# A change to a kernel

A Trainium2 kernel in raw Bass. Each change is traced through the code before it is run; then its result is given, and at the end why.

## The inputs

The reference program's inputs, by name, type and shape:

~~~text
L0_attn_x: float32 [4, 1024, 128]
L0_attn_W_Q: float32 [512, 128]
L0_attn_W_K: float32 [512, 128]
L0_attn_W_V: float32 [512, 128]
L0_attn_W_g_w: float32 [512, 128]
L0_attn_W_g_b: float32 [512]
L0_attn_W_O: float32 [128, 512]
L0_attn_decay_log: float32 [8]
L0_ffn_router_w: float32 [8, 128]
L0_ffn_w1: float32 [8, 256, 128]
L0_ffn_w2: float32 [8, 128, 256]
L1_attn_norm_w: float32 [128]
L1_attn_Win: float32 [128, 256]
L1_attn_b_in: float32 [256]
L1_attn_conv_w: float32 [256, 1, 4]
L1_attn_conv_b: float32 [256]
L1_attn_A: float32 [256, 16, 16]
L1_attn_Bm: float32 [256, 16, 1]
L1_attn_Cm: float32 [256, 1, 16]
L1_attn_Wout: float32 [256, 128]
L1_attn_b_out: float32 [128]
L1_ffn_router_w: float32 [128, 8]
L1_ffn_w1: float32 [8, 128, 512]
L1_ffn_b1: float32 [8, 512]
L1_ffn_w2: float32 [8, 512, 128]
L1_ffn_b2: float32 [8, 128]
L1_ffn_sw1: float32 [128, 512]
L1_ffn_sb1: float32 [512]
L1_ffn_sw2: float32 [512, 128]
L1_ffn_sb2: float32 [128]
~~~

## The kernel

This version passes the check below. Parts that the changes do not touch are left out, as marked.

~~~python
from contextlib import ExitStack
import numpy as np
import concourse.bass as bass
from concourse import mybir
F32 = mybir.dt.float32
U32 = mybir.dt.uint32
ALU = mybir.AluOpType
ACT = mybir.ActivationFunctionType
AX = mybir.AxisListType
P = 128
BATCH, SEQ, D = 4, 1024, 128
CHUNKS = SEQ // P
WIDE = BATCH * P
HEADS, DK = 8, 64
HD = HEADS * DK
PAIRS = HEADS // 2
# ... lines 17 to 19 left out
def at(i, per_turn, k):
    return i * per_turn + k
def wide(ap, n=BATCH):
    return ap.rearrange("p (b f) -> p b f", b=n)
class Scope:
    def __init__(self, nc, ctx, name):
        self.nc, self.ctx, self.name = nc, ctx, name
    def sb(self, name, cols, parts=P):
        return self.ctx.enter_context(self.nc.sbuf_tensor(f"{self.name}_{name}", [parts, cols], F32))
    def bank(self, name):
        return self.ctx.enter_context(self.nc.psum_tensor(f"{self.name}_{name}", [P, 512], F32))
    def sem(self, name):
        return self.ctx.enter_context(self.nc.semaphore(f"{self.name}_{name}"))
TILES = BATCH * CHUNKS
# ... lines 34 to 37 left out
GROUP = 2 * P
ROW = D + 1
NOWHERE = 4.0 * BATCH * SEQ
REGION = BATCH * SEQ
SORTED_ROWS = EXPERTS * REGION + GROUP
TAGGED = D + 2
CHOICES = 2 * BATCH
BLOCKS = 2 * BATCH * SEQ // GROUP + EXPERTS
# ... lines 46 to 48 left out
WEIGHED, SUMS_READ, PLACED = 3, 6, 13
class Statistics:
# ... lines 51 to 54 left out
    def of_chunk(self, dve, xs, i):
        for b in range(BATCH):
            last = dve.bn_stats(self.stats[:, bass.ds(i * 6 * BATCH + 6 * b, 6)], xs[:, bass.ds(i * WIDE + b * P, P)])
        return last
class Front:
    def __init__(self, S, ident, of, turns=2):
# ... lines 61 to 91 left out
    def normalize(self, dve, xs, i, k):
        for b in range(BATCH):
            last = dve.tensor_scalar(self.xn[k][:, b * P:(b + 1) * P], xs[:, bass.ds(i * WIDE + b * P, P)],
                                     self.of.mean[:, bass.ds(i * BATCH + b, 1)], self.of.rstd[:, bass.ds(i * BATCH + b, 1)],
# ... lines 96 to 105 left out
class BlockTable:
    def __init__(self, nc, ctx):
        self.first_row, self.weights_at = (ctx.enter_context(nc.sbuf_tensor(f"blocks_{n}", [P, TABLE], U32))
                                           for n in ("first_row", "weights_at"))
def attention_phase(nc, xs, of, x, wq, wk, wv, wg, bg, wo, decay_all, decay_pair, ident_d, lag_d, causal_d, tpos_d, left_d,
                    queue, results, coming, sorting, table, sorted_rows, router, rank, before,
                    powers):
    with ExitStack() as ctx:
        S = Scope(nc, ctx, "attn")
# ... lines 115 to 124 left out
        grid, over = S.sb("grid", REGION // GROUP), S.sb("over", EXPERTS * REGION // GROUP)
# ... lines 126 to 128 left out
        slot, last_slot = (ctx.enter_context(nc.sbuf_tensor(f"attn_{n}", [P, CHOICES], U32)) for n in ("slot", "last_slot"))
# ... lines 130 to 148 left out
        y, yT = [S.sb(f"y{k}", WIDE) for k in range(2)], S.sb("yT", PAIRS * WIDE)
        proj = [S.bank(f"proj{k}") for k in range(2)]
        score = ctx.enter_context(nc.psum_tensor("attn_score", [P, 1024], F32))
        av = ctx.enter_context(nc.psum_tensor("attn_av", [P, 1024], F32))
        front = Front(S, ident, of, 1)
        turn, stp = front.turn[0], S.bank("stp")
        names = ("decays taken squared power sort powed sort_cols sort_mm put sent sorted region_cleared loaded coming_in tables_in first_in x_loaded stat tables gmul xT proj "
                 "zeroed exp phi gate v ktr kd qd score a av den rden y stp state ytr yT out res").split()
# ... lines 157 to 170 left out
        by_expert = lambda t: t[:, :].rearrange("p (e b) -> p e b", e=EXPERTS)
        by_token = lambda t: t[:, :].rearrange("p (e b) -> p b e", e=EXPERTS)
        LG, WITHIN, TOTALS = (slice(384 + k * 32, 416 + k * 32) for k in range(3))
        all_regions = sorted_rows[0:EXPERTS * REGION, :].rearrange("(e c p r) f -> c p e (r f)", e=EXPERTS, c=CHUNKS, p=P)
        NTABLES, NWEIGHTS = 8, 5
        LAST = CHUNKS - 1
        def of_pair(t, p):
# ... lines 178 to 184 stand in the diff
                if c == 1:
                    sp.wait_ge(s["loaded"], 16 * NWEIGHTS)
                sp.dma_start(xs[:, c * WIDE:(c + 1) * WIDE].rearrange("p (b f) -> p b f", b=BATCH),
                             x_view[:, c]).then_inc(s["x_loaded" if c else "first_in"], 16)
            for dst, src in coming:
                sp.dma_start(dst[:, :], src).then_inc(s["coming_in"], 16)
            sp.wait_ge(s["zeroed"], 5)
            sp.dma_start(sorted_rows[EXPERTS * REGION:, :].rearrange("(p r) f -> p (r f)", p=P),
# ... lines 193 to 203 left out
        @block.scalar
        def _(act):
# ... lines 206 to 218 left out
            def evacuated(i, p, first=False):
                for k in range(2):
                    act.wait_ge(s["proj"], at(i, 16, 4 * p + k + 1))
                    if not first:
                        act.wait_ge(s["phi"], at(i, 8, 2 * p + k - 1))
                    act.activation(e[k][:, :], proj[k][:, :], ACT.Exp)
                    act.activation(r[k][:, :], proj[k][:, :], ACT.Relu).then_inc(s["exp"], 1)
                act.wait_ge(s["proj"], at(i, 16, 4 * p + 3))
                act.activation(v4[:, :, 2 * p:2 * p + 2, 0:DK],
                               proj[0][:, :].rearrange("p (b h j) -> p b h j", b=BATCH, h=2), ACT.Copy
                               ).then_inc(s["v"], 1)
                act.wait_ge(s["proj"], at(i, 16, 4 * p + 4))
                act.activation(of_pair(gate, p), proj[1][:, :], ACT.Tanh, bias=half_bg[:, p:p + 1],
# ... lines 232 to 240 left out
            def rows_of(j):
                act.wait_ge(s["sort"], at(j, SORT_STEPS, SHIFTED))
                act.wait_ge(s["taken"], at(j, 3, 1))
                for b in range(BATCH):
                    last_row = act.activation(xr[:, b * P:(b + 1) * P], xs[:, bass.ds(j * WIDE + b * P, P)], ACT.Identity,
                                              bias=shift[:, b:b + 1], scale=gain[:, b:b + 1])
                last_row.then_inc(s["sort_cols"], 1)
            def sorted_columns(j):
                act.wait_ge(s["sort_mm"], at(j, 3, 1))
                act.activation(xrT[:, :], turn[:, :], ACT.Copy).then_inc(s["sort_cols"], 1)
            def spread(j):
                act.wait_ge(s["sort"], at(j, SORT_STEPS, SORT_STEPS))
                act.activation(odds[:, :], apart[:, :], ACT.Exp).then_inc(s["sort_cols"], 1)
# ... lines 254 to 262 left out
            def step(i, p, last=False, sorts=True, weighs=True):
                if not last:
                    weighted_keys(i, p)
                if p == 2 and sorts:
                    rows_of(i - 1)
# ... lines 268 to 271 left out
                if p == 2 and sorts:
                    sorted_columns(i - 1)
                if p == 0 and weighs:
                    spread(i - 2)
# ... lines 276 to 286 left out
            evacuated(0, 0, first=True)
# ... lines 288 to 294 left out
                step(1, p)
            step(2, 0)
            with act.Fori(0, LAST - 3) as k:
                for p in range(1, PAIRS):
                    step(k + 2, p)
                step(k + 3, 0)
            for p in range(1, PAIRS):
                step(LAST - 1, p)
# ... lines 303 to 315 stand in the diff
            front.inverse_deviation(pool, (slice(0, BATCH),))
            pool.memset(zero[:, :], 0.0).then_inc(s["zeroed"], 1)
            pool.memset(empty[:, :], NOWHERE).then_inc(s["zeroed"], 1)
            pool.wait_ge(s["zeroed"], 2)
            pool.memset(empty[:, :].rearrange("p (r f) -> p r f", f=ROW)[:, :, 0:D], 0.0).then_inc(s["zeroed"], 1)
            pool.memset(vacant[:, :], NOWHERE).then_inc(s["zeroed"], 1)
            pool.wait_ge(s["zeroed"], 4)
            pool.memset(rows4(vacant)[:, :, 0:D], 0.0).then_inc(s["zeroed"], 1)
# ... lines 324 to 333 left out
            pool.sem_inc(s["taken"], 1)
            pool.sem_inc(s["sent"], 1)
            pool.wait_ge(s["tables"], NSETUP)
            def deviations(j):
                pool.wait_ge(s["sort"], at(j, SORT_STEPS, DEVIATING))
                pool.sem_inc(front.held, 1)
                pool.tensor_tensor(of.rstd[:, bass.ds(j * BATCH, BATCH)], of.vpe[:, bass.ds(j * BATCH, BATCH)],
                                   of.mhalf[:, 0:BATCH], ALU.pow).then_inc(s["powed"], 1)
            def rows_kept(j, copies=sent_rows):
# ... lines 343 to 346 left out
                pool.wait_ge(s["put"], at(j, PLACED, WEIGHED))
                pool.sem_inc(front.held, 1)
                for k in range(2):
                    pool.tensor_copy(rows4(copies[k])[:, :, D:TAGGED], tag3[:, k * BATCH:(k + 1) * BATCH]
                                     ).then_inc(s["taken"], 1)
                pool.wait_ge(s["taken"], at(j, 3, 3))
                pool.sem_inc(front.held, 1)
                pool.tensor_scalar(ids, ids, float(P), None, ALU.add).then_inc(s["taken"], 1)
            def sent_off(j, which, copies=sent_rows, slots=slot):
                pool.wait_ge(s["put"], at(j, PLACED, PLACED))
                pool.wait_ge(s["region_cleared"], at(j, 16, 32))
                pool.sem_inc(front.held, 1)
                for n in which:
                    k, b = divmod(n, BATCH)
                    pool.indirect_dma_start(sorted_rows, bass.IndirectOffsetOnAxis(slots[:, n:n + 1], 0),
# ... lines 362 to 387 left out
            front.power(pool, 1, bass.ds(BATCH, BATCH))
# ... lines 389 to 409 left out
                step(LAST - 1, p)
            for p in range(PAIRS):
                step(LAST, p, True)
            sent_off(LAST - 2, range(6, 8))
            landed(LAST - 2)
            deviations(LAST)
            rows_kept(LAST - 1)
            sent_off(LAST - 1, range(8))
            rows_kept(LAST, [kT[:, k * 2 * WIDE:(k + 1) * 2 * WIDE] for k in range(2)])
            sent_off(LAST, range(8), [kT[:, k * 2 * WIDE:(k + 1) * 2 * WIDE] for k in range(2)], last_slot)
            pool.wait_ge(s["sorted"], NSORTED * CHUNKS)
        @block.tensor
        def _(pe):
            def token_columns(i):
                front.transpose(pe, i, 0)
            def queries_keys(i, p, first=False):
                for k, (W, free) in enumerate(((WQ, s["v"]), (WK, s["gate"]))):
                    if not first:
                        pe.wait_ge(free, at(i, 4, p))
                    pe.matmul(proj[k][:, :], W[:, p * P:(p + 1) * P], xT[:, :], start=True,
                              stop=True).then_inc(s["proj"], 1)
            def values_gates(i, p):
                pe.wait_ge(s["exp"], at(i, 8, 2 * p + 1))
                for b in range(BATCH):
                    mm = pe.matmul(proj[0][:, b * P:(b + 1) * P], xT[:, b * P:(b + 1) * P], WV[:, p * P:(p + 1) * P],
                                   start=True, stop=True)
                mm.then_inc(s["proj"], 1)
                pe.wait_ge(s["exp"], at(i, 8, 2 * p + 2))
                pe.matmul(proj[1][:, :], WG[:, p * P:(p + 1) * P], xT[:, :], start=True,
                          stop=True).then_inc(s["proj"], 1)
            def new_state(i, p, sorts=True, places=True):
# ... lines 441 to 443 left out
                if p == 1 and places:
                    pe.wait_ge(s["put"], at(i - 2, PLACED, SUMS_READ))
# ... lines 446 to 455 left out
            def scores(i, p, first):
                pe.wait_ge(s["phi"], at(i, 8, 2 * p + 2))
                if not first:
                    pe.wait_ge(s["a"], at(i, 4, p))
                for b in range(BATCH):
                    cols = slice(p * WIDE + b * P, p * WIDE + (b + 1) * P)
                    for h in range(2):
                        rows = slice(h * DK, (h + 1) * DK)
                        mm = pe.matmul(score[:, h * WIDE + b * P:h * WIDE + (b + 1) * P], kT[rows, cols], qT[rows, cols],
                                       start=True, stop=True)
                mm.then_inc(s["score"], 1)
            def carried(i, p, first):
                pe.wait_ge(s["qd"], at(i, 4, p + 1))
                pe.wait_ge(s["state"], at(i, 4, p + 1))
                if not first:
                    pe.wait_ge(s["y"], at(i, 4, p))
                for b in range(BATCH):
                    cols = slice(p * WIDE + b * P, p * WIDE + (b + 1) * P)
                    for h in range(2):
                        rows = slice(h * DK, (h + 1) * DK)
                        pe.matmul(av[:, h * 512 + b * (DK + 1):h * 512 + (b + 1) * (DK + 1)], qd[rows, cols],
                                  st4[rows, p, b, :], start=(b == 0), stop=False, skip_group_check=True)
            def rows_turned(j):
                pe.wait_ge(s["sort_cols"], at(j, SORT_PARTS, ROWS_MADE))
                for b in range(BATCH):
                    mm = pe.transpose(turn[:, b * P:(b + 1) * P], xr[:, b * P:(b + 1) * P], ident[:, :])
                mm.then_inc(s["sort_mm"], 1)
            def logits_of(j, bank=stp, cols=LG):
                pe.wait_ge(s["sort_cols"], at(j, SORT_PARTS, COLUMNS_MADE))
                for b in range(BATCH):
                    mm = pe.matmul(bank[:, cols.start + b * EXPERTS:cols.start + (b + 1) * EXPERTS],
                                   xrT[:, b * P:(b + 1) * P], router[:, :], start=True, stop=True)
                mm.then_inc(s["sort_mm"], 1)
            def counted(j, bank=stp, within=WITHIN, totals=TOTALS):
                pe.wait_ge(s["sort"], at(j, SORT_STEPS, CHOSEN))
                pe.matmul(bank[:, within], before[:, :], either[:, :], start=True, stop=True)
                pe.matmul(bank[:, totals], ones[:, :], either[:, :], start=True, stop=True).then_inc(s["sort_mm"], 1)
            def keys_turned(i, p, first, sorts=True):
# ... lines 494 to 497 left out
                elif not first:
                    pe.wait_ge(s["yT"], at(i, 4, p))
# ... lines 500 to 517 left out
            def combined(i):
                pe.wait_ge(s["yT"], at(i, 4, PAIRS + 1))
                for b in range(BATCH):
                    for p in range(PAIRS):
                        cols = slice(p * WIDE + b * P, p * WIDE + (b + 1) * P)
                        mm = pe.matmul(stp[:, b * P:(b + 1) * P], yT[:, cols], WO[:, p * P:(p + 1) * P],
                                       start=(p == 0), stop=(p == PAIRS - 1))
                mm.then_inc(s["out"], 1)
            def step(i, p, first=False, last=False, sorts=True, places=True):
                ahead_of = (i, p - 1) if p else (i - 1, PAIRS - 1)
                scores(i, p, first)
                carried(i, p, first)
                if not first and not (last and p):
                    new_state(*ahead_of, sorts, places)
                if not last:
                    keys_turned(i, p, first, sorts)
# ... lines 534 to 536 left out
                if p == 1 and places:
# ... lines 538 to 541 left out
                    counted(i - 2)
                if p == 3 and sorts:
                    if last:
                        pe.wait_ge(s["put"], at(i - 2, PLACED, SUMS_READ))
                    else:
                        pe.wait_ge(s["state"], at(i, 4, 7))
                    logits_of(i - 1)
                if not first:
                    if last:
                        pe.wait_ge(s["yT"], at(i, 4, p))
# ... lines 552 to 559 left out
                if p == 1 and not last:
                    pe.wait_ge(s["yT"], at(i, 4, 2))
                    token_columns(i + 1)
                if p == 2 and sorts:
                    pe.wait_ge(s["yT"], at(i, 4, 3))
                    rows_turned(i - 1)
                if p == 0 and not first:
# ... lines 567 to 576 left out
            step(0, 0, first=True, sorts=False, places=False)
            for p in range(1, PAIRS):
                step(0, p, sorts=False, places=False)
            step(1, 0, sorts=False, places=False)
            pe.wait_ge(s["zeroed"], 7)
            pe.wait_ge(s["coming_in"], 16 * len(coming))
            for p in range(1, PAIRS):
                step(1, p, places=False)
            step(2, 0, places=False)
# ... lines 586 to 589 left out
            for p in range(1, PAIRS):
                step(LAST - 1, p)
            for p in range(PAIRS):
                step(LAST, p, last=True)
            pe.wait_ge(s["yT"], at(LAST, 4, PAIRS))
            outputs_turned(LAST, PAIRS - 1)
            pe.wait_ge(s["sort"], at(LAST - 1, SORT_STEPS, LOGITS_READ))
            combined(LAST)
# ... lines 598 to 603 stand in the diff
                if k:
                    pe.wait_ge(s["power"], m - NT + 1)
                if m >= 2:
                    pe.wait_ge(s["power"], m - 1)
                at_bank = m % 2 * 512
                for left, right, bank in ((powers.c3, powers.b3, score), (powers.b3, powers.c3, av)):
                    for k_, g in enumerate(range(SETS[q].start, SETS[q].stop)):
                        for rows in ROWS:
                            mm = pe.matmul(bank[rows, at_bank + k_ * (n + HALF):at_bank + (k_ + 1) * (n + HALF)],
                                           left[rows, g, n:n + HALF], right[rows, g, 0:n + HALF], start=True, stop=True)
                mm.then_inc(s["squared"], 1)
            pe.wait_ge(s["zeroed"], 11)
# ... lines 616 to 629 stand in the diff
            dve.memset(v1[:, :], 1.0)
            dve.memset(state[:, :], 0.0).then_inc(s["state"], PAIRS)
            dve.wait_ge(s["first_in"], 16)
            of.of_chunk(dve, xs, 0).then_inc(s["stat"], 1)
            dve.wait_ge(s["stat"], 1)
            front.moments_of(dve, 0, slice(0, BATCH))
            dve.wait_ge(s["tables_in"], 16 * NTABLES)
            dve.tensor_scalar(tmp[:, :], dl[:, :], -1.0, None, ALU.mult).then_inc(s["gmul"], 1)
# ... lines 638 to 648 left out
            dve.sem_inc(s["yT"], 1)
# ... lines 650 to 664 left out
            def gated(i, p):
                dve.wait_ge(s["gate"], at(i, 4, p + 1))
                dve.wait_ge(s["ytr"], at(i, 4, p + 1))
                dve.scalar_tensor_tensor(of_pair(yT, p), of_pair(gate, p), 1.0, turn[:, :], ALU.add, ALU.mult
                                         ).then_inc(s["yT"], 1)
# ... lines 670 to 681 left out
            def added(i):
                dve.wait_ge(s["out"], at(i, 1, 1))
                xc = xs[:, bass.ds(i * WIDE, WIDE)]
# ... lines 685 to 690 left out
            def moments(j):
                tiles = bass.ds(j * BATCH, BATCH)
# ... lines 693 to 707 left out
            def shifts(j):
                tiles = bass.ds(j * BATCH, BATCH)
# ... lines 710 to 715 left out
            spread = lambda t: t[:, :].unsqueeze(1).to_broadcast([P, EXPERTS, BATCH])
            def largest(j, n, values, best, mask):
                dve.tensor_reduce(best[:, :], by_token(values), AX.X, ALU.max).then_inc(s["sort"], 1)
                after(j, n + 1)
                dve.tensor_tensor(by_expert(eq), by_expert(values), spread(best), ALU.is_equal).then_inc(s["sort"], 1)
# ... lines 721 to 725 left out
                dve.tensor_tensor(by_expert(mask), by_expert(eq), spread(top), ALU.is_equal).then_inc(s["sort"], 1)
# ... lines 727 to 740 left out
            def after_put(j, n):
                dve.wait_ge(s["put"], at(j, PLACED, n))
                dve.sem_inc(front.held, 1)
            def weights_of(j):
                dve.wait_ge(s["sort_cols"], at(j, SORT_PARTS, SPREAD))
                dve.wait_ge(s["taken"], at(j, 3, 1))
                dve.sem_inc(front.held, 1)
                dve.tensor_scalar(whole[:, :], odds[:, :], 1.0, None, ALU.add).then_inc(s["put"], 1)
                after_put(j, 1)
                dve.reciprocal(tag3[:, 0:BATCH, 1], whole[:, :]).then_inc(s["put"], 1)
                after_put(j, 2)
                dve.tensor_tensor(tag3[:, BATCH:, 1], tag3[:, 0:BATCH, 1], odds[:, :], ALU.mult).then_inc(s["put"], 1)
            def placed(j, bank=stp, slots=slot):
                dve.wait_ge(s["sort_mm"], at(j, 3, 3))
                dve.sem_inc(front.held, 1)
                dve.tensor_tensor_scan(incl[:, :], restart[:, :], bank[:, TOTALS], 0.0, ALU.mult, ALU.add).then_inc(s["put"], 1)
                after_put(j, 4)
                dve.tensor_tensor(pos[:, :], incl[:, :], bank[:, TOTALS], ALU.subtract).then_inc(s["put"], 1)
                after_put(j, 5)
                dve.tensor_tensor(pos[:, :], pos[:, :], bank[:, WITHIN], ALU.add).then_inc(s["put"], 1)
                after_put(j, 6)
                dve.tensor_tensor(by_expert(pos), by_expert(pos),
                                  sorting.place[:, :].unsqueeze(2).to_broadcast([P, EXPERTS, BATCH]), ALU.add
                                  ).then_inc(s["put"], 1)
                after_put(j, 7)
                dve.tensor_tensor(sorting.place[:, :], sorting.place[:, :], by_expert(incl)[:, :, BATCH - 1], ALU.add
                                  ).then_inc(s["put"], 1)
                dve.tensor_tensor(rest[:, :], pos[:, :], first_mask[:, :], ALU.mult).then_inc(s["put"], 1)
                dve.tensor_tensor(eq[:, :], pos[:, :], second_mask[:, :], ALU.mult).then_inc(s["put"], 1)
                after_put(j, 10)
                dve.tensor_reduce(slot_f[:, 0:BATCH], by_token(rest), AX.X, ALU.add).then_inc(s["put"], 1)
                dve.tensor_reduce(slot_f[:, BATCH:], by_token(eq), AX.X, ALU.add).then_inc(s["put"], 1)
                if slots is slot:
                    dve.wait_ge(s["sent"], at(j, 1, 1))
                after_put(j, 12)
                dve.tensor_copy(slots[:, :], slot_f[:, :]).then_inc(s["put"], 1)
            def step(i, p, first=False, last=False, sorts=True, places=True):
                ahead_of = (i, p - 1) if p else (i - 1, PAIRS - 1)
                if not first and not (last and p):
                    kept_state(*ahead_of)
                masked(i, p)
                if p == 1 and not last:
                    dve.wait_ge(front.rstd_ready, 3 if sorts else 2)
# ... lines 784 to 796 stand in the diff
                if p == 1 and sorts:
                    shifts(i - 1)
                if p == 3 and sorts and not last:
                    chosen(i - 1)
            dve.wait_ge(s["gmul"], 3)
            for p in range(AHEAD_PAIRS):
                for k in range(2):
                    feature(0, p, k)
# ... lines 805 to 808 left out
            step(0, 0, first=True)
            for p in range(1, PAIRS):
                step(0, p, sorts=False, places=False)
# ... lines 812 to 818 left out
            for p in range(1, PAIRS):
                step(1, p, places=False)
# ... lines 821 to 833 left out
            weights_of(LAST - 1)
            placed(LAST - 1, proj[0])
            shifts(LAST)
            logits_read(LAST, proj[1])
            chosen(LAST)
            weights_of(LAST)
            placed(LAST, proj[0], last_slot)
            o = slice(0, 1)
            done = [0]
            def tabled(ins):
                done[0] += 1
                ins.then_inc(s["put"], 1)
                dve.wait_ge(s["put"], at(CHUNKS, PLACED, done[0]))
            dve.wait_ge(s["put"], at(LAST, PLACED, PLACED))
            tabled(dve.scalar_tensor_tensor(count[o, :], tpos[o, 0:EXPERTS], -float(REGION), sorting.place[o, :], ALU.mult,
                                            ALU.add))
            tabled(dve.tensor_scalar(grid[o, :], tpos[o, 0:REGION // GROUP], float(GROUP), -float(GROUP + REGION), ALU.mult,
                                     ALU.add))
            shape = [1, EXPERTS, REGION // GROUP]
# ... lines 853 to 865 left out
            tabled(dve.tensor_scalar(base[o, :], expert[o, :], float(REGION), -float(GROUP), ALU.mult, ALU.add))
            tabled(dve.scalar_tensor_tensor(offset[o, :], offset[o, :], float(GROUP), base[o, :], ALU.mult, ALU.add))
# ... lines 868 to 871 left out
def first_largest(dve, values, rank, best, eq, mask, chain):
    by_expert = lambda t: t.rearrange("p e n -> p n e")
    spread = lambda t: t.unsqueeze(1).to_broadcast([P, EXPERTS, TILES])
    chain(dve.tensor_reduce(best, by_expert(values), AX.X, ALU.max))
    chain(dve.tensor_tensor(eq, values, spread(best), ALU.is_equal))
    chain(dve.tensor_tensor(eq, eq, rank, ALU.mult))
    chain(dve.tensor_reduce(best, by_expert(eq), AX.X, ALU.max))
    chain(dve.tensor_tensor(mask, eq, spread(best), ALU.is_equal))
def mixture_phase(nc, name, act_fn, W1, W2, ident, table, sorted_rows, results):
    with ExitStack() as ctx:
        S = Scope(nc, ctx, name)
        HB = HID0 // P
        BODY = 4
        rows = [S.sb(f"rows{k}", 2 * TAGGED) for k in range(BODY)]
        cols = [S.sb(f"cols{k}", GROUP) for k in range(2)]
        w1, w2 = ([S.sb(f"{n}{k}", HID0) for k in range(2)] for n in ("w1", "w2"))
        hT = [S.sb(f"hT{k}", HB * GROUP) for k in range(2)]
        outs = [S.sb(f"outs{k}", GROUP) for k in range(BODY)]
        tags = S.sb("tags", 4 * BODY)
        target = ctx.enter_context(nc.sbuf_tensor(f"{name}_target", [P, 2 * BODY], U32))
        turn, hid, outp = ([S.bank(f"{n}{k}") for k in range(2)] for n in ("turn", "hid", "outp"))
        s = {n: S.sem(n) for n in ("rows_read turned cols hid act outp outs w1_in w2_in sent held").split()}
        fetched, written = ([S.sem(f"{n}{k}") for k in range(BODY)] for n in ("fetched", "written"))
# ... lines 895 to 901 stand in the diff
        def _(sp):
            with sp.Fori(0, TABLE // BODY) as k:
# ... lines 904 to 910 stand in the diff
        @block.gpsimd
        def _(pool):
            pool.sem_inc(s["sent"], BODY)
            def sent_back(k, q):
                pool.wait_ge(s["outs"], at(k, BODY, q + 3))
                pool.sem_inc(s["held"], 1)
                for j in range(2):
                    n = 2 * q + j
                    pool.indirect_dma_start(results, bass.IndirectOffsetOnAxis(target[:, n:n + 1], 0),
# ... lines 920 to 934 left out
        @block.tensor
        def _(pe):
            pe.sem_inc(s["hid"], 2)
            pe.sem_inc(s["outp"], 2)
            def turned(k, q):
                pe.wait_ge(fetched[q], at(k, 16, 16))
                pe.wait_ge(s["cols"], at(k, BODY, q + 1))
                for j in range(2):
                    mm = pe.transpose(turn[q % 2][:, j * P:(j + 1) * P], rows[q][:, j * TAGGED:j * TAGGED + D], ident[:, :])
                mm.then_inc(s["turned"], 1)
            def hidden_of(k, q):
# ... lines 946 to 948 left out
                for m in range(HB):
                    mm = pe.matmul(hid[q % 2][:, m * GROUP:(m + 1) * GROUP], w1[q % 2][:, m * P:(m + 1) * P], cols[q % 2][:, :],
                                   start=True, stop=True)
                mm.then_inc(s["hid"], 1)
            def output_of(k, q):
# ... lines 954 to 956 left out
                for j in range(2):
                    for m in range(HB):
                        mm = pe.matmul(outp[q % 2][:, j * P:(j + 1) * P], hT[q % 2][:, m * GROUP + j * P:m * GROUP + (j + 1) * P],
# ... lines 960 to 969 left out
        @block.scalar
        def _(act):
            act.sem_inc(s["act"], 2)
            def first_weights(k, q):
                e = act.value_load(table.weights_at[0:1, bass.ds(k * BODY + q, 1)], min_val=0, max_val=(EXPERTS - 1) * HID0)
                act.wait_ge(s["hid"], at(k, BODY, q + 1))
                act.activation(w1[q % 2][:, :], W1[:, bass.ds(e, HID0)], ACT.Copy).then_inc(s["w1_in"], 1)
# ... lines 977 to 984 left out
        @block.vector
        def _(dve):
# ... lines 987 to 989 left out
            def second_weights(k, q):
                e = dve.value_load(table.weights_at[0:1, bass.ds(k * BODY + q, 1)], min_val=0, max_val=(EXPERTS - 1) * HID0)
                dve.wait_ge(s["outp"], at(k, BODY, q + 1))
                dve.tensor_copy(w2[q % 2][:, :], W2[:, bass.ds(e, HID0)]).then_inc(s["w2_in"], 1)
            def columns_of(k, q, ahead=False):
# ... lines 995 to 998 left out
                dve.tensor_copy(cols[q % 2][:, :], turn[q % 2][:, 0:GROUP]).then_inc(s["cols"], 1)
                dve.tensor_copy(tag4[:, q], by_row(rows[q])[:, :, D:TAGGED]).then_inc(s["rows_read"], 1)
# ... lines 1001 to 1018 left out
SLOT_TURNS = CAPACITY // GROUP
SLOTS = EXPERTS * CAPACITY
assert CAPACITY % GROUP == 0 and SEQ <= (SLOT_TURNS - 1) * GROUP
# ... lines 1022 to 1027 left out
        self.ident, self.before, self.R = S.sb("ident", P), S.sb("before", P), S.sb("router", EXPERTS)
# ... lines 1029 to 1032 left out
def routed_phase(nc, xs, of, queue_in, results, out, routing, w1, w2, b1, b2, sw1, sw2, sb1, sb2):
    with ExitStack() as ctx:
        S = Scope(nc, ctx, "routed")
        HB = HID1 // P
        NE = EXPERTS * TILES
        ident, before, R, left, tpos = routing.ident, routing.before, routing.R, routing.left, routing.tpos
# ... lines 1039 to 1042 left out
        taken = S.sb("taken", EXPERTS)
# ... lines 1044 to 1053 left out
        slot = ctx.enter_context(nc.sbuf_tensor("routed_slot", [P, 2 * TILES], U32))
        target = ctx.enter_context(nc.sbuf_tensor("routed_target", [P, 2 * KEPT_BACK], U32))
        crossed, bound = S.sb("crossed", 2 * NE), S.sb("bound", 1)
        scatters_f, groups_f = S.sb("scatters_f", EXPERTS), S.sb("groups_f", SLOT_TURNS)
        scatters_due = ctx.enter_context(nc.sbuf_tensor("routed_scatters_due", [P, EXPERTS], U32))
        groups_due = ctx.enter_context(nc.sbuf_tensor("routed_groups_due", [P, 1], U32))
        hT = [S.sb(f"hT{k}", HB * WIDE) for k in range(2)]
        xc = [S.sb(f"xc{k}", WIDE) for k in range(2)]
        rows = [S.sb(f"rows{k}", 2 * ROW) for k in range(4)]
        cols = [S.sb(f"cols{k}", GROUP) for k in range(2)]
        outs = [S.sb(f"outs{k}", GROUP) for k in range(KEPT_BACK)]
# ... lines 1065 to 1068 left out
        s = {n: S.sem(n) for n in ("spread shared_in late_in columns kept lg_mm lg_out chain expd exped masked prefix slots "
                                   "s_hid s_act s_outp s_evac due dispatched sent "
                                   "e_turned e_cols rows_read e_hid e_act e_outp e_outs weighed scaled "
                                   "first_in combined combined_pool stored").split()}
        fetched = [S.sem(f"fetched{k}") for k in range(4)]
        written = [S.sem(f"written{k}") for k in range(IN_FLIGHT)]
        shared_loads = [(SW1, sw1), (SW2, sw2), (SB1, sb1), (SB2, sb2)]
        late = [(W1, w1), (W2, w2), (B1, b1), (B2, b2)]
# ... lines 1077 to 1083 stand in the diff
        @block.sync
        def _(sp):
            for dst, src in shared_loads:
                sp.dma_start(dst[:, :], src).then_inc(s["shared_in"], 16)
            for dst, src in late:
                sp.dma_start(dst[:, :], src).then_inc(s["late_in"], 16)
            sp.wait_ge(s["due"], 2)
            for t in range(GROUPS_OUT):
# ... lines 1092 to 1095 left out
                sp.dma_start(by_row(rows[t % 4][:, :]), queue_in[e * CAPACITY + i * GROUP:e * CAPACITY + (i + 1) * GROUP, :]
# ... lines 1097 to 1110 left out
        @block.gpsimd
        def _(pool):
            front.inverse_deviation(pool)
            pool.memset(restart[:, :], 1.0).then_inc(s["spread"], 1)
            pool.wait_ge(s["spread"], 1)
            pool.memset(restart[:, :].rearrange("p (k n) -> p k n", n=TILES)[:, :, 0:1], 0.0).then_inc(s["spread"], 1)
            with pool.Fori(0, CHUNKS // 2) as i:
                for k in range(2):
                    pool.wait_ge(front.normal, at(i, 2, k + 1))
                    pool.sem_inc(front.held, 1)
                    pool.tensor_copy(by_row(XN[:, bass.ds(i * 2 * BATCH * ROW + k * BATCH * ROW, BATCH * ROW)])[:, :, 0:D],
# ... lines 1122 to 1129 left out
            for choice in range(2):
                for b in range(BATCH):
                    for c in range(CHUNKS):
# ... lines 1133 to 1135 left out
                        pool.indirect_dma_start(queue_in, bass.IndirectOffsetOnAxis(slot[:, n:n + 1], 0),
# ... lines 1137 to 1143 left out
            for t in range(GROUPS_OUT):
# ... lines 1145 to 1147 left out
                for j in range(2):
                    n = t % KEPT_BACK * 2 + j
                    pool.indirect_dma_start(results, bass.IndirectOffsetOnAxis(target[:, n:n + 1], 0),
# ... lines 1151 to 1161 left out
        @block.tensor
        def _(pe):
            def logits_of(i, k):
                pe.wait_ge(s["columns"], at(i, 2, k + 1))
                pe.wait_ge(s["lg_out"], at(i, 2, k + 1))
                again = P // EXPERTS
                for b in range(BATCH):
                    mm = pe.matmul(outp[k][:, b * P:(b + 1) * P].rearrange("p (r e) -> p r e", r=again),
                                   xc[k][:, b * P:(b + 1) * P],
                                   R[:, :].unsqueeze(1).to_broadcast([P, again, EXPERTS]), start=True, stop=True)
                mm.then_inc(s["lg_mm"], 1)
            front.transpose(pe, 0, 0)
            with pe.Fori(0, CHUNKS // 2 - 1) as i:
                front.transpose(pe, i * 2 + 1, 1)
                logits_of(i, 0)
                front.transpose(pe, i * 2 + 2, 0)
                logits_of(i, 1)
            front.transpose(pe, CHUNKS - 1, 1)
            logits_of(CHUNKS // 2 - 1, 0)
            logits_of(CHUNKS // 2 - 1, 1)
# ... lines 1182 to 1205 left out
            def turned(t):
# ... lines 1207 to 1209 left out
                for j in range(2):
                    mm = pe.transpose(front.turn[t % 2][:, j * P:(j + 1) * P], rows[t % 4][:, j * ROW:j * ROW + D],
                                      ident[:, :])
                mm.then_inc(s["e_turned"], 1)
            def hidden_of(t):
                e = t % EXPERTS
                pe.wait_ge(s["e_cols"], t + 1)
                for h in range(HB // 2):
# ... lines 1218 to 1220 left out
                    for m in (2 * h, 2 * h + 1):
                        mm = pe.matmul(banks[q % 4][:, (m % 2) * GROUP:(m % 2 + 1) * GROUP],
# ... lines 1223 to 1225 left out
            def output_of(t):
# ... lines 1227 to 1230 left out
                for j in range(2):
                    for m in range(HB):
                        mm = pe.matmul(outp[t % 2][:, j * P:(j + 1) * P],
                                       hT[t % 2][:, m * GROUP + j * P:m * GROUP + (j + 1) * P],
# ... lines 1235 to 1253 left out
        @block.scalar
        def _(act):
            act.sem_inc(s["lg_mm"], 2)
            with act.Fori(0, CHUNKS // 2) as i:
                for k in range(2):
                    act.wait_ge(front.turned, at(i, 2, k + 1))
                    act.activation(XT[:, bass.ds(i * 2 * WIDE + k * WIDE, WIDE)], front.turn[k][:, :], ACT.Copy)
# ... lines 1261 to 1282 left out
            for t in range(GROUPS_OUT):
# ... lines 1284 to 1286 left out
                for h in range(HB // 2):
                    q = t * HB // 2 + h
                    act.wait_ge(s["e_hid"], q + 1)
                    for m in (2 * h, 2 * h + 1):
                        last = act.activation(hT[t % 2][:, m * GROUP:(m + 1) * GROUP],
                                              banks[q % 4][:, (m % 2) * GROUP:(m % 2 + 1) * GROUP], ACT.Silu,
# ... lines 1293 to 1300 left out
        @block.vector
        def _(dve):
# ... lines 1303 to 1324 left out
            def logits_kept(i, k):
                dve.wait_ge(s["lg_mm"], at(i, 2, k + 3))
                dve.tensor_copy(by_chunk(logits[:, :])[:, :, :, bass.ds(i * 2 + k, 1)],
# ... lines 1328 to 1342 left out
            spread = lambda t: t[:, :].unsqueeze(1).to_broadcast([P, EXPERTS, TILES])
            chain(dve.tensor_reduce(best[:, :], experts_inside(L), AX.X, ALU.max))
            dve.tensor_tensor(L, L, spread(best), ALU.subtract).then_inc(s["expd"], 1)
# ... lines 1346 to 1348 left out
            chain(dve.tensor_tensor(L, L, spread(w_a), ALU.mult))
# ... lines 1350 to 1355 left out
            dve.wait_ge(s["spread"], 2)
# ... lines 1357 to 1360 left out
            chain(dve.tensor_scalar(taken[:, :], incl[:, TILES - 1:NE:TILES], float(CAPACITY), None, ALU.min))
            P2 = by_tile(pos[:, NE:])
            chain(dve.tensor_tensor(P2, P2, taken[:, :].unsqueeze(2).to_broadcast([P, EXPERTS, TILES]), ALU.add))
# ... lines 1364 to 1374 left out
            chain(dve.tensor_scalar(bound[few, :], lane[few, :], float(GROUP), float(GROUP), ALU.mult, ALU.add))
            I2 = by_tile(incl[few, NE:])
            chain(dve.tensor_tensor(I2, I2, taken[few, :].unsqueeze(2).to_broadcast([SLOT_TURNS, EXPERTS, TILES]), ALU.add))
# ... lines 1378 to 1382 left out
            chain(dve.tensor_reduce(bound[:, :], taken[:, :], AX.X, ALU.max))
# ... lines 1384 to 1388 left out
            chain(dve.tensor_tensor(second_choice[:, :].rearrange("p (e t) -> p e t", e=EXPERTS),
                                    position[:, :].unsqueeze(1).to_broadcast([P, EXPERTS, turns]),
                                    taken[:, :].unsqueeze(2).to_broadcast([P, EXPERTS, turns]), ALU.is_ge))
# ... lines 1392 to 1407 left out
            def columns_of(t):
# ... lines 1409 to 1413 left out
                dve.tensor_copy(cols[t % 2][:, :], front.turn[t % 2][:, 0:GROUP]).then_inc(s["e_cols"], 1)
                if t >= KEPT_BACK:
                    dve.wait_ge(s["sent"], t - KEPT_BACK + 1)
                dve.tensor_tensor(target[:, 2 * k:2 * k + 2].unsqueeze(1), by_row(rows[t % 4][:, :])[:, :, D].unsqueeze(1),
                                  by_turn[:, e, i:i + 1, :], ALU.add).then_inc(s["rows_read"], 1)
            def kept_of(t):
                e = t % EXPERTS
                dve.wait_ge(s["e_outp"], t + 1)
                dve.tensor_tensor(wide(outs[t % KEPT_BACK][:, :], 2), wide(outp[t % 2][:, 0:GROUP], 2),
# ... lines 1423 to 1451 left out
POS = 16
GC = P // POS
GROUPS = D_IN // GC
HALVES = D_IN // P
# ... lines 1456 to 1459 left out
LEVELS = 5
SCANS = 5
assert 2 ** LEVELS == REACH and 2 ** SCANS == SUPERS
AHEAD = 4
RMS_EPS = 1e-6
HALF = P // 2
ROWS = [slice(h * HALF, (h + 1) * HALF) for h in range(2)]
# ... lines 1467 to 1473 stand in the diff
        self.own, self.ident, self.own_half = S.sb("own", GC), S.sb("ident", P), S.sb("own_half", GC // 2)
        self.NW, self.WIN, self.BIN = S.sb("NW", 1), S.sb("WIN", D_IN), S.sb("BIN", HALVES)
        self.CW, self.CB = S.sb("CW", HALVES * TAPS), S.sb("CB", HALVES)
        self.WOUT, self.BOUT = S.sb("WOUT", HALVES * D), S.sb("BOUT", D)
        self.loads = [(self.AB, t["a_cols_b"]), (self.AC, t["a_rows_c"]), (self.own, t["own"]), (self.ident, t["ident"]),
                      (self.NW, t["norm_w"]), (self.WIN, t["win"]), (self.BIN, t["b_in"]), (self.CW, t["conv_w"]),
                      (self.CB, t["conv_b"]), (self.WOUT, t["wout"]), (self.BOUT, t["b_out"])]
# ... lines 1481 to 1497 left out
def state_space_phase(nc, xs, of, powers, scratch, sorting, results):
    with ExitStack() as ctx:
        S = Scope(nc, ctx, "ssm")
# ... lines 1501 to 1517 left out
        yT = big_a[:, 0:HALVES * BATCH * SEQ].rearrange("p (h t) -> p h t", h=HALVES)
# ... lines 1519 to 1538 left out
        LEFT = LEVELS * NT - FILLED
# ... lines 1540 to 1542 left out
            return (m - FIRST) // STEP, (m - FIRST) % STEP
        def set_of(m):
            k, q = divmod(FILLED + m, NT)
            return 2 ** k, q
        back = [turn_buf[:, k * CHUNKS * WIDE:(k + 1) * CHUNKS * WIDE] for k in range(2)]
        result_view = results.rearrange("(k b c p) f -> p k c b f", k=2, b=BATCH, p=P)
        ROUND = 16
        def on_act(n):
# ... lines 1551 to 1557 stand in the diff
                if c >= 2:
                    sp.wait_ge(back_in[c % 2], 32 * (c // 2))
                for k in range(2):
                    sp.dma_start(wide(back[k][:, c * WIDE:(c + 1) * WIDE]), result_view[:, k, c]).then_inc(back_in[c % 2], 16)
            sp.wait_ge(s["g_out"], 2)
            width = POS - 1 + REACH
            sp.dma_start(scratch.rearrange("(d g n) -> d g n", d=GC, g=GROUPS), g3).then_inc(s["windows"], 16)
            sp.wait_ge(s["windows"], 16)
            for d in range(GC):
                window = bass.AP(tensor=scratch.tensor, offset=scratch.offset + d * GROUPS * width,
                                 ap=[[1, POS], [width, GROUPS], [1, REACH]])
                sp.dma_start(tw[d * POS:(d + 1) * POS, :, :], window).then_inc(s["windows"], 16)
        @block.gpsimd
# ... lines 1571 to 1610 left out
        @block.tensor
        def _(pe):
            def squares(m):
# ... lines 1614 to 1621 left out
                for left, right, bank in ((c3, b3, pb[m % 3]), (b3, c3, pb[3 + m % 2])):
                    for k_, g in enumerate(range(SETS[q].start, SETS[q].stop)):
                        for rows in ROWS:
                            mm = pe.matmul(bank[rows, k_ * (n + HALF):(k_ + 1) * (n + HALF)], left[rows, g, n:n + HALF],
                                           right[rows, g, 0:n + HALF], start=True, stop=True)
# ... lines 1627 to 1712 left out
            def scan(j, q):
# ... lines 1714 to 1719 left out
                for k, g in enumerate(range(SETS[q].start, SETS[q].stop)):
                    for rows in ROWS:
                        mm = pe.matmul(pb[m % 3][rows, k * BATCH * n:(k + 1) * BATCH * n].rearrange("p (b s) -> p b s", b=BATCH),
                                       c3[rows, g, AT_C:AT_C + HALF], h4[rows, g, :, 1:1 + n], start=True, stop=True)
                mm.then_inc(s["scan"], 1)
            def square(j, q):
# ... lines 1726 to 1733 left out
                for k, g in enumerate(range(SETS[q].start, SETS[q].stop)):
                    for rows in ROWS:
                        mm = pe.matmul(pb[5 + m % 3][rows, k * n:(k + 1) * n], b3[rows, g, AT_B:AT_B + HALF],
                                       c3[rows, g, AT_C + HALF - n:AT_C + HALF], start=True, stop=True)
                if j < SCANS - 2:
                    if m >= 2:
                        pe.wait_ge(s["squared_b"], m - 1)
                    for k, g in enumerate(range(SETS[q].start, SETS[q].stop)):
                        for rows in ROWS:
                            mm = pe.matmul(pb[3 + m % 2][rows, k * HALF:(k + 1) * HALF], c3[rows, g, AT_C:AT_C + HALF],
                                           b3[rows, g, AT_B:AT_B + HALF], start=True, stop=True)
# ... lines 1745 to 1769 left out
            for m in range(SUPER):
                rows = ys[:, m, :].rearrange("p (h d j) -> p h j d", h=HALVES, j=POS)
                for h in range(HALVES):
                    for jq in range(4):
                        bank_free(n3)
                        for k in range(4):
                            mm = pe.transpose(pb[4 + n3 % 4][:, k * P:(k + 1) * P], rows[:, h, 4 * jq + k, :], ident[:, :])
# ... lines 1777 to 1779 left out
            for b in range(BATCH):
                for part in range(2):
# ... lines 1782 to 1784 left out
                    for k in range(4):
                        t0 = b * SEQ + (4 * part + k) * P
                        for h in range(HALVES):
                            mm = pe.matmul(pb[n % 2][:, k * P:(k + 1) * P], yT[:, h, t0:t0 + P],
# ... lines 1789 to 1799 left out
        def third_turn(n3):
            m, h, jq = n3 // 8, n3 // 4 % 2, n3 % 4
            return (yT[:, h, :].rearrange("p (c m j) -> p m j c", m=SUPER, j=POS)[:, m, 4 * jq:4 * jq + 4, :],
                    wide(pb[4 + n3 % 4][:, :], 4))
        @block.scalar
# ... lines 1805 to 1892 left out
        @block.vector
# ... lines 1894 to 1997 left out
def build(nc, t, out):
    with ExitStack() as ctx:
        xs = ctx.enter_context(nc.sbuf_tensor("xs", [P, CHUNKS * WIDE], F32))
        of = Statistics(Scope(nc, ctx, "norm"))
        queue_in = nc.dram_tensor("queue_in", (SLOTS, ROW), F32, kind="Internal").ap()
        results = nc.dram_tensor("results", (2 * BATCH * SEQ, D), F32, kind="Internal").ap()
        sorted_rows = nc.dram_tensor("sorted_rows", (SORTED_ROWS, TAGGED), F32, kind="Internal").ap()
        mixed = nc.dram_tensor("mixed", (2 * BATCH * SEQ, D), F32, kind="Internal").ap()
        scratch = nc.dram_tensor("responses", (GC * GROUPS * (POS - 1 + REACH),), F32, kind="Internal").ap()
        routing = Routing(Scope(nc, ctx, "routing"), t)
        with ExitStack() as until_spaced:
            powers = Powers(Scope(nc, until_spaced, "powers"), t)
            sorting = Sorting(Scope(nc, until_spaced, "sorting"))
            with ExitStack() as until_mixed:
# ... lines 2012 to 2016 left out
                attention_phase(nc, xs, of, t["x"], t["wq"], t["wk"], t["wv"], t["wg"], t["bg"], t["wo"], t["decay_all"],
                                t["decay_pair"], t["ident"], t["lag"], t["causal"], t["tpos"], t["left"],
                                queue_in, results, coming + powers.loads + routing.loads, sorting, table, sorted_rows, R, rank,
                                routing.before, powers)
                mixture_phase(nc, "moe0", ACT.Gelu, W1, W2, ident, table, sorted_rows, mixed)
# ... lines 2022 to 2080 left out
~~~

## The check

Each version is built for the chip and then run in the instruction-level simulator with its race detector on. The run must end, and the outputs must be finite and agree with the reference within bounds. A version can fail by a data race, a semaphore race, a deadlock, NaN or inf, wrong values, a read of memory that it has not written, or a refusal by the build. The simulator fills memory that was never written with NaN and refuses most reads of bytes that still belong to an earlier tile.

## Change 1, to the kernel above

~~~diff
--- before.py
+++ after.py
@@ -178,7 +178,7 @@
             return t[:, p * WIDE:(p + 1) * WIDE]
         def target(i, p):
             return (i, p + AHEAD_PAIRS) if p + AHEAD_PAIRS < PAIRS else (i + 1, p + AHEAD_PAIRS - PAIRS)
-        block = ctx.enter_context(nc.Block())
+        block = ctx.enter_context(nc.Block(no_gpsimd_drain=True))
         @block.sync
         def _(sp):
             for c in range(CHUNKS):
@@ -303,13 +303,10 @@
             for p in range(PAIRS):
                 step(LAST, p, True)
             spread(LAST - 1)
+            rows_of(LAST)
+            sorted_columns(LAST)
+            spread(LAST)
             for m in range(FILLED):
-                if m == 4:
-                    rows_of(LAST)
-                if m == 5:
-                    sorted_columns(LAST)
-                if m == 9:
-                    spread(LAST)
                 power_kept(m)
         @block.gpsimd
         def _(pool):
@@ -598,6 +595,11 @@
             pe.wait_ge(s["v"], CHUNKS * PAIRS)
             pe.wait_ge(s["gate"], CHUNKS * PAIRS)
             counted(LAST - 1, proj[0])
+            pe.wait_ge(s["yT"], at(LAST, 4, PAIRS + 1))
+            rows_turned(LAST)
+            logits_of(LAST, proj[1])
+            pe.wait_ge(s["put"], at(LAST - 1, PLACED, SUMS_READ))
+            counted(LAST, proj[0])
             def squares(m):
                 k, q = divmod(m, NT)
                 n = 2 ** k
@@ -616,14 +618,6 @@
             pe.wait_ge(s["a"], CHUNKS * PAIRS)
             pe.wait_ge(s["y"], CHUNKS * PAIRS)
             for m in range(FILLED):
-                if m == 5:
-                    pe.wait_ge(s["yT"], at(LAST, 4, PAIRS + 1))
-                    rows_turned(LAST)
-                if m == 6:
-                    logits_of(LAST, proj[1])
-                if m == 9:
-                    pe.wait_ge(s["put"], at(LAST - 1, PLACED, SUMS_READ))
-                    counted(LAST, proj[0])
                 squares(m)
         @block.vector
         def _(dve):
@@ -784,13 +778,13 @@
                     front.normalize(dve, xs, i + 1, 0)
                 if not first:
                     gated(*ahead_of)
-                if p == 1 and places:
-                    weights_of(i - 2)
-                    placed(i - 2)
                 if p == 3 and sorts:
                     logits_read(i - 1)
                 ahead = not (last and p >= PAIRS - AHEAD_PAIRS)
                 divided(i, p, (lambda k: feature(*target(i, p), k)) if ahead else (lambda k: None))
+                if p == 1 and places:
+                    weights_of(i - 2)
+                    placed(i - 2)
                 if p == 0 and not first:
                     added(i - 1)
                     moments(i - 1)
@@ -895,7 +889,7 @@
         by_row = lambda t: t[:, :].rearrange("p (j f) -> p j f", f=TAGGED)
         tag4 = tags[:, :].rearrange("p (q j f) -> p q j f", q=BODY, f=2)
         assert BLOCKS % BODY == 0 and TABLE % BODY == 0
-        block = ctx.enter_context(nc.Block())
+        block = ctx.enter_context(nc.Block(no_gpsimd_drain=True))
         def later(k, q, n):
             return k + (q + n) // BODY, (q + n) % BODY
         @block.sync
@@ -904,7 +898,7 @@
                 for q in range(BODY):
                     first = sp.value_load(table.first_row[0:1, bass.ds(k * BODY + q, 1)], min_val=0, max_val=EXPERTS * REGION)
                     sp.wait_ge(s["rows_read"], at(k, BODY, q + 1))
-                    sp.dma_start(by_row(rows[q]), sorted_rows[bass.ds(first, GROUP), :].rearrange("(j p) f -> p j f", p=P)
+                    sp.dma_start(by_row(rows[q]), sorted_rows[bass.ds(first, GROUP), :].rearrange("(p j) f -> p j f", p=P)
                                  ).then_inc(fetched[q], 16)
             for q in range(BODY):
                 sp.wait_ge(fetched[q], 16 * TABLE // BODY)
@@ -1077,7 +1071,7 @@
         by_tile = lambda t: t.rearrange("p (e n) -> p e n", e=EXPERTS)
         by_chunk = lambda t: t.rearrange("p (e b c) -> p b e c", e=EXPERTS, b=BATCH)
         by_row = lambda t: t.rearrange("p (n f) -> p n f", f=ROW)
-        block = ctx.enter_context(nc.Block())
+        block = ctx.enter_context(nc.Block(no_gpsimd_drain=True))
         out_view = out.rearrange("b (c p) f -> p c b f", p=P)
         result_view = results.rearrange("(k b c p) f -> p k c b f", k=2, b=BATCH, p=P)
         second_in = [(fetched[c % 4], 16 * (GROUPS_OUT // 4 + c // 4 + 1)) for c in range(CHUNKS)]
@@ -1467,7 +1461,7 @@
 SET = 4
 SETS = [slice(g, g + SET) for g in range(0, GROUPS, SET)]
 NT = len(SETS)
-FILLED = 20
+FILLED = 24
 class Powers:
     def __init__(self, S, t):
         self.AB, self.AC = S.sb("AB", GROUPS * (STATES + 1)), S.sb("AC", GROUPS * (STATES + 1))
@@ -1551,7 +1545,7 @@
             return n % 2 == 0
         def copies(n):
             return n // 2 + 1
-        block = ctx.enter_context(nc.Block())
+        block = ctx.enter_context(nc.Block(no_gpsimd_drain=True))
         @block.sync
         def _(sp):
             for c in range(CHUNKS):
~~~

### Trace

1. The hunks in order.
- Four `nc.Block()` calls (attention, mixture, routed, state space) become `nc.Block(no_gpsimd_drain=True)`. This touches each block's end on GpSimd.
- ScalarE tail: `rows_of(LAST)`, `sorted_columns(LAST)`, `spread(LAST)` move ahead of every `power_kept(m)`. Buffers xr, xrT, odds, and `sort_cols`.
- TensorE tail: `rows_turned(LAST)`, `logits_of(LAST, proj[1])`, `counted(LAST, proj[0])` move ahead of all `squares(m)`, with their two waits. Banks turn, proj[1], proj[0], and `sort_mm`.
- VectorE step: `weights_of(i - 2)` and `placed(i - 2)` move from before `divided(i, p)` to after it. Semaphore `put`, the stp bank.
- Mixture load: `"(j p) f -> p j f"` becomes `"(p j) f -> p j f"`.
- `FILLED` goes from 20 to 24.

2. The tail order. LAST = 7. Can TensorE and ScalarE now lock? TensorE runs `combined(7)`, then `counted(6, proj[0])`, then waits `yT` >= at(7,4,5) = 33. VectorE's first increment of `yT` is `dve.sem_inc(s["yT"], 1)`, so 32 gated pairs give 33, and `combined(7)` already waited for that value. `rows_turned(7)` then waits for ScalarE's `rows_of(7)`, which waits for `sort` SHIFTED of 7 and `taken` >= 22. VectorE reaches `shifts(LAST)` after `placed(LAST - 1, proj[0])`, which needs `sort_mm` >= at(6,3,3). That comes from `counted(6)`, already ahead on TensorE.

3. The `taken` wait. One initial increment and three per `rows_kept` give 22 when `rows_kept(6)` has finished. GpSimd runs it after `landed(LAST - 2)` and `deviations(LAST)`. It needs `put` WEIGHED of 6 from `weights_of(6)`, which needs `spread(6)`. ScalarE still issues `spread(LAST - 1)` before the moved lines. No cycle appears there.

4. The rest of the chain: `rows_turned(7)` -> `sorted_columns(7)` -> `logits_of(7, proj[1])` -> `logits_read(LAST, proj[1])` and `chosen(LAST)` -> `spread(7)` on ScalarE and `counted(7)` on TensorE. None of these printed steps waits for `squared` or `power`. ScalarE starts `power_kept` only after `spread(7)`, and TensorE starts `squares` only after `counted(7)`. Both engines make the moves in compatible order, so `squares(0)` and `power_kept(0)` meet afterwards.

5. Banks in that tail. Does `rows_turned(7)` overwrite turn before VectorE has read it? `gated` reads turn and increments `yT`; the wait for 33 covers the last gating. Does `logits_of(7, proj[1])` overwrite a projection? `pe.wait_ge(s["gate"], CHUNKS * PAIRS)` precedes it. Does `counted(7, proj[0])` overwrite sums of chunk 6? The wait is `put` >= at(6,13,6). In `placed`, after three increments by `weights_of`, the scan is 4, the subtraction is 5 and the `bank[:, WITHIN]` add is 6. All three PSUM reads are behind it. The Trainium skill's PSUM page warns that two engines must not share a bank and quadrant at once; these waits keep them apart. `squares` uses score and av only, after the `a` and `y` waits.

6. xr and odds. `rows_of(7)` rewrites xr after `sorted_columns(6)`, whose `sort_mm` wait followed the chunk 6 transposes. `spread(7)` rewrites odds after VectorE read chunk 6: `chosen(7)` follows `weights_of(6)` in VectorE's code, and `placed(6)` passes the after_put waits beyond WEIGHED in between. Closed.

7. `placed(i - 2)` after `divided(i, 1)`. Middle trip, i = 4: `weights_of(2)`, `placed(2)`. TensorE's stp reuse is guarded by `if p == 1 and places: pe.wait_ge(s["put"], at(i - 2, PLACED, SUMS_READ))` in `new_state(4, 1)`. Its caller uses `ahead_of = (i, p - 1)`, so this runs in TensorE's step(4, 2). Could `divided(4, 1)` need output of TensorE's step(4, 2)? Its name and position tie it to the numerators of pair 1, issued in step(4, 1). `token_columns(5)` in step 1 waits `yT` >= 18, which is `gated(4, 0)`, still ahead of `divided`. `counted(2)` needs `chosen(2)`, made in VectorE's step(3, 3). No printed cycle.

8. ScalarE beside it. `rows_of(3)` in step(4, 2) waits `taken` >= 10, thus `rows_kept(2)`, thus `weights_of(2)`. That sits after ScalarE's step(4, 1), where pair 1's work is issued. `feature(*target(4, 1), k)` needs an evacuation no later than that step by its indexing. GpSimd's step body is left out: whether it puts `rows_kept(i - 2)` ahead of work that `divided(i, 1)` needs cannot be read.

9. VectorE neighbours. `after_put` waits stand between dependent operations of `placed`, so nothing relied on distance from `divided`. `shifts(i - 1)` still follows `placed(i - 2)`, so the order against the `sort` steps is kept. rest and eq are next rewritten in pair 3. Closed.

10. The row rearrangement. A group has 256 rows; formerly row j*128+p went to partition p, slot j, and now row 2p+j does. Shapes are [128, 2, 130] on both sides and the 256-row dynamic range is unchanged. Is a row separated from its tag? Each row is TAGGED = 130 floats with its tag in columns 128 and 129, and both move together. `turned` takes `rows[q][:, j * TAGGED:j * TAGGED + D]`; the tags are read from the same slot. `output_of` puts slot j in outp columns j*P, and `sent_back` uses `target[:, 2q + j]`. The result is a permutation within one expert's group, undone by the scatter. Reads also become one 260-float run per partition.

11. FILLED = 24. D_IN is 256 by the two projection halves, so GROUPS = 32 and NT = 8, giving m = 20..23: k = 2, q = 4..7, n = 4. Bank columns reach 4*(4+64) = 272, below 512. `power` >= m - 7 (13..16) and >= m - 1 are met by the ScalarE loop over the same `FILLED`. Afterwards `set_of(0)` = divmod(24, 8) = (3, 0), so n = 8, and LEFT = 16. The placement using FIRST and STEP is left out.

12. The missing drain. Attention ends with `pool.wait_ge(s["sorted"], NSORTED * CHUNKS)`, so its scatters are complete. The last `ids` add increments `taken` to 25, and no printed line waits for that value. Whether the block's end still orders GpSimd's compute against the next phase's reuse of those bytes depends on the builder. The Trainium skill's GPSIMD page warns that consecutive Pool instructions are no barrier between cores, so the later DMA wait alone does not prove it. The endings of the other GpSimd blocks are left out. This remains a possible race, not a shown one.

13. Weighing. The moved tails agree between engines, the bank reads are guarded, and the permutation carries its tags. The riskiest new access is `counted(LAST, proj[0])`, closed by the SUMS_READ wait. The remaining risks are a race through the missing drain and, less likely, an unseen cycle through GpSimd's step. The forecast is that the version passes.

Verdict before the run: it passes the check (chance of passing: 70 in 100).

### Result

The version failed with a data race.

~~~text
RaceCondition: Single-core race (core 0)
WRITE(moe0_w11) without proper synchronization with prior op WRITE(attn_tags) which is Pool instruction #176, but this WRITE is only synchronized with Pool instructions through #175.
Prior Instruction I-1040 :  PL TensorScalarPtr out=[dt.float32@attn_tags_set:[[16, 128], [2, 8]]] in=[dt.float32@attn_tags_set:[[16, 128], [2, 8]], 128] op0=AluOpType.add reverse0=False op1=AluOpType.bypass reverse1=False apply_transpose=False is_tensor_scalar_addr=False is_scalar_tensor_tensor=False is_tensor_tensor_scan=False negate_second_output=False  update:S[attn_taken]++1
Current Instruction I-4604 : ACT Activation out=[dt.float32@moe0_w11_set:[[256, 128], [1, 256]]] in=[dt.float32@mixture_W1_set:R[Activation_tmp_4602][[2048, 128], [1, 256]], 0, 1, 0] func=ActivationFunctionType.Copy  update:S[moe0_w1_in]++1
~~~

## Trying a fix

Step 12 found it: Pool #176, the TensorScalarPtr on attn_tags, is the last `ids` add, the increment of `taken` to 25 that no printed line awaits. ACT's moe0_w11 write is ordered only through #175. GpSimd must await at(LAST, 3, 4) = 25 before the undrained block ends.

~~~diff
--- before.py
+++ after.py
@@ -415,4 +415,5 @@
             rows_kept(LAST, [kT[:, k * 2 * WIDE:(k + 1) * 2 * WIDE] for k in range(2)])
             sent_off(LAST, range(8), [kT[:, k * 2 * WIDE:(k + 1) * 2 * WIDE] for k in range(2)], last_slot)
+            pool.wait_ge(s["taken"], at(LAST, 3, 4))
             pool.wait_ge(s["sorted"], NSORTED * CHUNKS)
         @block.tensor
~~~

The wait counts the initial increment and three from each of eight `rows_kept` calls, 1 + 24 = 25, so it is met and cannot lock. It puts the last add before GpSimd reaches the block's end, and the drain stays off. No memory is added. The remaining risk is a second fault this race hid: unprinted GpSimd endings of the mixture, routed or state space block, or the scan placement with FILLED = 24. Passing is more likely than not. Chance of passing: 70 in 100.

The patched version passed the check.

The run confirms that awaiting 25 removes the reported race; the patched version was not run on a chip. It cures the fault: Pool now leaves the attention block only after the last add completes. The sole new wait gives up only a possible overlap of that add with the block's end, and keeps all of the change. The pass shows no second fault, but tested no hunk alone. The try's "must" is too strict: any completion wait that puts the add before the `moe0_w11` write would do, and restoring the drain of the attention block alone is another way. Six of the eight `rows_kept` calls stand in left-out lines, but the printed wait for at(LAST, 3, 3) = 24 just before the last add also gives 25.

## Why change 1 failed

An engine-attached increment fires on completion, and the Trainium skill's GPSIMD page states that completion gates whatever waits on the instruction's semaphore and does not hold back the next Pool instruction. The closing wait on `sorted` counts scatters, by its name since their increments are left out, while the add increments `taken`. Before the change the GpSimd drain at the block's end protected these bytes. A late add could corrupt weights on a chip; whether a core can lag past all the scatters was not run, so harm is unclear.

The trace in hindsight. Step 12 reached the place and then let it go: it left the order to the builder as "a possible race, not a shown one", and step 13 forecast a pass. Step 13 also wrongly called `counted(LAST, proj[0])`, a guarded access, the riskiest one; the unguarded one was the reuse of the bytes of the last add.

It assumed, unchecked, that something else at the block's end might order the add. The printed code argued against that: the flag removes the GpSimd drain by name, `with ExitStack() as ctx` frees the attention buffers, and `mixture_phase` follows at once. Step 12 named no new owner of the bytes. `first_weights` waits only for `hid`, which `pe.sem_inc(s["hid"], 2)` raises at the start, so its printed lines ask nothing of Pool.

The recounted values 33, 22, 10, 18, 272 and 13 to 16 hold. The unseen cycle that steps 8 and 13 feared is not in the patched version, which keeps the moved `placed` and passed. It also keeps all four blocks without the drain.

To carry over. When a block's GpSimd drain is removed, ask which later buffers may reuse bytes that its Pool instructions read or write. Then check that a wait covering the completion of those instructions, or a drain of Pool, comes before the reuse, for example on Pool before the block ends or on the engine that uses the bytes next.
